# A change to a kernel

A Trainium2 kernel in raw Bass. Each change is traced through the code before it is run; then its result is given, and at the end why.

## The inputs

From the reference program:

~~~python
kernel_name = 'mk_perceiver_d1_seqx_r4_7f30c4'
~~~

The reference program's inputs, by name, type and shape:

~~~text
x: float32 [16, 64, 256]
ctx_1024: float32 [16, 1024, 256]
L0_xattn_cos: float32 [1024, 32]
L0_xattn_sin: float32 [1024, 32]
L0_xattn_ln_lat_g: float32 [256]
L0_xattn_ln_lat_b: float32 [256]
L0_xattn_ln_ctx_g: float32 [256]
L0_xattn_ln_ctx_b: float32 [256]
L0_xattn_Wq: float32 [256, 1024]
L0_xattn_Wkv: float32 [256, 2048]
L0_xattn_Wo: float32 [1024, 256]
L0_xattn_bo: float32 [256]
L0_attn_Wqkv: float32 [768, 256]
L0_attn_bqkv: float32 [768]
L0_attn_Wout: float32 [256, 256]
L0_attn_bout: float32 [256]
L0_attn_proj: float32 [16, 16, 64]
L0_ffn_Wg: float32 [256, 8]
L0_ffn_W1: float32 [8, 256, 1024]
L0_ffn_b1: float32 [8, 1024]
L0_ffn_W2: float32 [8, 1024, 256]
L0_ffn_b2: float32 [8, 256]
~~~

## The kernel

This version passes the check below. Parts that the changes do not touch are left out, as marked.

~~~python
from contextlib import ExitStack
import numpy as np
import concourse.bass as bass
from concourse import mybir
F32 = mybir.dt.float32
F32R = mybir.dt.float32r
U32 = mybir.dt.uint32
I32 = mybir.dt.int32
ALU = mybir.AluOpType
ACT = mybir.ActivationFunctionType
P = 128
B, N, D = 16, 64, 256
S = 1024
H, DH = 16, 64
HALF = DH // 2
INNER = H * DH
KC = D // P
PAIRS = H // 2
ST = S // P
TOK = B * N
TT = TOK // P
STEPS = B * PAIRS
QUADS = STEPS // 4
HT = ST // 2
HALF_S = S // 2
TILES = B * ST
# ... lines 27 to 32 left out
E = 8
# ... lines 34 to 40 left out
AH, AD, AM = 16, 16, 64
# ... lines 42 to 44 left out
def build(nc, x, ctx_1024, cos, sin, lat_g, lat_b, ctx_g, ctx_b, Wq, Wkv, Wo, bo, Wqkv, bqkv, Wout, bout, proj,
          Wg, W1, b1, W2, b2, out):
    with ExitStack() as ctx:
        def sem(name):
            return ctx.enter_context(nc.semaphore(name))
        def sb(name, shape, dt=F32, scope=ctx):
            return scope.enter_context(nc.sbuf_tensor(name, shape, dt))
        ident = sb("ident", [P, P])
        consts = sb("consts", [P, 8])
        vecs = sb("vecs", [P, 4, KC])
        bcol = sb("bcol", [P, KC, HALF])
        l_parts = sb("l_parts", [P, 4])
        g_last = sb("g_last", [P, 1])
        bst = sb("bst", [P, 2, 6])
        mv = sb("mv", [P, 2, 2])
        ve = sb("ve", [P, 2])
        rstd = sb("rstd", [P, 2])
# ... lines 62 to 78 stand in the diff
        before = sb("before", [P, TT + 1, E])
        numbers = sb("numbers", [P, 1])
        wg = sb("wg", [P, KC, E])
        cvec = sb("cvec", [P, 2])
        xattn = ctx.enter_context(ExitStack())
# ... lines 84 to 86 left out
        ctab = sb("ctab", [P, S], F32, xattn)
        stab = sb("stab", [P, S], F32, xattn)
        ct = sb("ct", [P, 3, 2, KC, HALF_S], F32R, xattn)
        xc = sb("xc", [P, 3, 2, HT, D], F32R, xattn)
        with ExitStack() as first:
# ... lines 92 to 97 left out
            xl_st6 = sb("xl_st6", [P, TT, 6], F32, first)
            xl_mom = sb("xl_mom", [P, TT, 2], F32, first)
            xl_vpe = sb("xl_vpe", [P, TT], F32, first)
# ... lines 101 to 110 left out
        kw = sb("kw", [P, 2, S], F32, xattn)
        kr = sb("kr", [P, 2, S], F32, xattn)
# ... lines 113 to 175 left out
        wo = sb("wo", [P, PAIRS, D], F32, lin)
# ... lines 177 to 185 left out
        w2_hi, w2_lo, h_lo = (w2_hi_0, w2_hi_1), (w2_lo_0, w2_lo_1), (h_lo_0, h_lo_1)
        xs = sb("xs", [P, XB, D + 2], F32, lin)
        gb2 = sb("gb2", [P, 2, D], F32, lin)
# ... lines 189 to 194 stand in the diff
        psK, psS = flat[:, 0:1024], flat[:, 1024:2048]
        psZ, psT, psO = (bank[:, 4], bank[:, 6]), bank[:, 5], (bank[:, 5, D:D + 4 * N], bank[:, 7, 0:4 * N])
        heads = bank[:, 2:4].rearrange("p h (t n) -> p h t n", n=N)
# ... lines 198 to 203 left out
        vec2_ld, wout_ld, misc_ld, b2_ld, proj_ld = (sem(n) for n in ("vec2_ld", "wout_ld", "misc_ld", "b2_ld", "proj_ld"))
# ... lines 205 to 213 left out
        vbd_ones = sem("vbd_ones")
# ... lines 215 to 229 left out
        xl_nmr_done, xl_norm_act = sem("xl_nmr_done"), sem("xl_norm_act")
        latT_ps, latT_done, latT_dve = sem("latT_ps"), sem("latT_done"), sem("latT_dve")
# ... lines 232 to 239 stand in the diff
        s_ps, exp_done, clamp_done, p_hi_done, p_lo_done = sem("s_ps"), sem("exp_done"), sem("clamp_done"), sem("p_hi_done"), sem("p_lo_done")
        z_ps, zt_done, o_ps, o_half, o_sum, o_done = (
            sem(n) for n in ("z_ps", "zt_done", "o_ps", "o_half", "o_sum", "o_done"))
        part_hi_done, part_lo_done, h_split = sem("part_hi_done"), sem("part_lo_done"), sem("h_split")
        y_ps, y_done, bo_ld, x2_ld, xbo_done = (sem(n) for n in ("y_ps", "y_done", "bo_ld", "x2_ld", "xbo_done"))
        def wait(eng, s, count):
            if count > 0:
                eng.wait_ge(s, count)
        def there(j):
            return 0 <= j < STEPS
        def due(j, first):
            return j >= first and (j - first) % 4 == 0 and (j - first) // 4 < QUADS
        def expert_of(eng, g):
# ... lines 253 to 258 stand in the diff
            return [j % PAIRS // 4 * 4 + j % 2 * 2 + a for a in range(2)]
        def last_key(h):
            return h // 2 * PAIRS + 5 + h % 2 * 2
        def step_part(whole, j):
            return whole[:, j // 2 % 2, j % 2].rearrange("p t c -> p (t c)")
        def quad_cols(n):
            return n // 2 * N, n % 2 * 4
        def hT(g, f):
            return raw[:, 1, g % 2 * 4 + f // 2, f % 2 * ROWS:(f % 2 + 1) * ROWS]
# ... lines 268 to 289 left out
        def _(sp):
            def context(b, i):
                tiles = slice(2 * i, 2 * i + 2)
                sp.dma_start(raw[:, b % 2, tiles], ctx_1024[b].rearrange("(p t) d -> p t d", t=ST)[:, tiles]).then_inc(ctx_ld[i], 16)
            sp.dma_start(cs_raw[:, 0], cos.rearrange("(p t) i -> p t i", t=ST)).then_inc(cs_ld, 16)
            sp.dma_start(cs_raw[:, 1], sin.rearrange("(p t) i -> p t i", t=ST)).then_inc(cs_ld, 16)
            for i in range(2):
                half = slice(i * TT // 2, (i + 1) * TT // 2)
# ... lines 298 to 302 left out
            for i in range(ST // 2):
                context(0, i)
            sp.dma_start(wk_raw[:], kv[:, :, 0:INNER]).then_inc(wk_ld, 16)
            sp.dma_start(wv[:], kv[:, :, INNER:2 * INNER]).then_inc(wv_ld, 16)
            sp.dma_start(w_last[:], Wkv[D - 1, INNER:2 * INNER].partition_broadcast(P)).then_inc(w_last_ld, 16)
            sp.dma_start(g_last[:], ctx_g[D - 1:D].partition_broadcast(P)).then_inc(w_last_ld, 16)
            sp.wait_ge(latT_ps, TT)
            for i in range(ST // 2):
# ... lines 311 to 330 stand in the diff
                    wait(sp, o_done, n)
                    sp.dma_start(l_parts[:], zt[P - 1:P, KC - 1].rearrange("o (p e) -> o p e", e=4)).then_inc(lsum_ld, 16)
                if due(j, 7):
                    n = (j - 7) // 4
                    sp.wait_ge(o_sum, 2 * n + 2)
                    sp.dma_start(l_rows.rearrange("q h (p e) -> (q h p) e", e=4), l_parts[:]).then_inc(lsum_ld, 16)
                if due(j, 8):
                    n = (j - 8) // 4
                    sp.wait_ge(lsum_ld, 64 * n + 32)
                    for h in range(2):
                        sp.dma_start(lsum[h * DH:(h + 1) * DH, :].rearrange("p (q c) -> p q c", q=2), l_rows[:, h].partition_broadcast(DH)).then_inc(lsum_ld, 16)
# ... lines 342 to 351 stand in the diff
            for i in range(2):
                sp.dma_start(wv[P - 1:P, KC - 1, i * 512:(i + 1) * 512], bias_rows[HALF * i:HALF * i + 1, :]).then_inc(bias_ld, 16)
            for j in range(STEPS + 5):
                step(j)
                if ST <= j < ST + AH:
                    h = j - ST
                    r = h % 8 * AD
                    if h == 0:
                        sp.wait_ge(feat_w_zero, 1)
                    sp.dma_start(feat_w[r:r + AD, h // 8, h % 2 * AM:(h % 2 + 1) * AM], proj[h]).then_inc(proj_ld, 16)
                if j in (STEPS - 14, STEPS - 12):
# ... lines 363 to 380 stand in the diff
                    sp.dma_start(wo[:, half], Wo.rearrange("(g p) n -> p g n", p=P)[:, half]).then_inc(wo_ld, 16)
            sp.wait_ge(ku_done, 2 * STEPS)
            sp.dma_start(v_bias[:], bqkv[2 * D:3 * D].partition_broadcast(P)).then_inc(misc_ld, 16)
# ... lines 384 to 386 left out
            def accumulate_from(t):
                sp.wait_ge(x2_done, t + 1)
                sp.dma_start(acc[t * P:(t + 1) * P, :], raw[:, 0, t]).then_inc(acc_st, 16)
# ... lines 390 to 396 left out
            sp.dma_start(b2_all[:], b2.partition_broadcast(P)).then_inc(b2_ld, 16)
# ... lines 398 to 402 left out
            def rows_in(g):
                at = sp.value_load(group_at[0:1, g:g + 1], min_val=0, max_val=E * TOK)
# ... lines 405 to 436 left out
        def _(pool):
# ... lines 438 to 443 left out
            pool.iota(fill[:, D:D + 1], [[1, 1]], base=TOK, channel_multiplier=1, allow_small_or_imprecise_dtypes=True).then_inc(fill_done, 1)
            pool.wait_ge(consts_done, 1)
# ... lines 446 to 457 stand in the diff
                pool.wait_ge(xl_stats, (c + 1) * TT // 2)
                pool.tensor_tensor(xl_vpe[:, t], xl_mom[:, t, 1], eps, ALU.add).then_inc(xl_var, 1)
                pool.wait_ge(xl_var, 3 * c + 1)
                pool.tensor_tensor(xl_sum[:, t], xl_vpe[:, t], eps, ALU.mult).then_inc(xl_var, 1)
                pool.wait_ge(xl_var, 3 * c + 2)
                pool.tensor_tensor(xl_vpe[:, t], xl_sum[:, t], xl_mom[:, t, 1], ALU.add).then_inc(xl_var, 1)
                pool.wait_ge(xl_var, 3 * c + 3)
                pool.tensor_tensor(xl_rsd[:, t], xl_vpe[:, t], consts[:, 2:3].to_broadcast([P, TT // 2]), ALU.pow).then_inc(xl_rstd, 1)
                pool.wait_ge(xl_rstd, c + 1)
                pool.tensor_tensor(xl_sum[:, t], xl_mom[:, t, 0], xl_rsd[:, t], ALU.mult).then_inc(xl_nmr_done, 1)
                pool.wait_ge(xl_nmr_done, 2 * c + 1)
                pool.tensor_scalar(xl_nmr[:, t], xl_sum[:, t], -1.0, None, ALU.mult).then_inc(xl_nmr_done, 1)
            def step(j):
                if there(j + 1):
                    i = (j + 1) % 2
                    pool.wait_ge(ku_done, 2 * (j + 2))
                    if j >= 0:
# ... lines 475 to 485 stand in the diff
                    pool.wait_ge(x_hi_done, j + 5)
                    pool.tensor_tensor(xc[:, n, 1, t, 0:D - 1], raw[:, (j + 4) // ST % 2, (j + 4) % ST, 0:D - 1], xc[:, n, 0, t, 0:D - 1].bitcast(F32),
                                       ALU.subtract).then_inc(x_lo_done, 1)
            def constants():
# ... lines 490 to 494 left out
                pool.wait_ge(mask_done, 1)
                pool.affine_select(out=square[:], in_=square[:], compare_op=ALU.is_ge, fill=0.0, base=0,
# ... lines 497 to 510 stand in the diff
                pool.wait_ge(l_var[c], t + 1)
                pool.tensor_tensor(rsd[:, c, t:t + 1], vpe[:, c, t:t + 1], cvec[:, 0:1], ALU.pow).then_inc(l_rstd[c], 1)
            def output_bias(t):
                if t == 0:
                    pool.wait_ge(bo_ld, 32)
                pool.wait_ge(xn_done[0], t + 1)
                pool.tensor_tensor(raw[:, 0, t], raw[:, 0, t], bout_all[:], ALU.add).then_inc(x1b_done, 1)
# ... lines 518 to 553 left out
        def _(act):
            for f, tab in enumerate((ctab, stab)):
                act.wait_ge(tab_ps, f + 1)
                act.copy(tab[:], (psK, psS)[f]).then_inc(tab_done, 1)
            act.wait_ge(tab_ps, 3)
            act.copy(vecs[:].rearrange("p v k -> p (v k)"), psZ[0][:, 0:4 * KC]).then_inc(vec_done, 1)
            def lat_turned(t):
                act.wait_ge(latT_ps, t + 1)
                for k in range(1 if t < TT // 2 else KC):
                    last = act.activation(latT[:, k, t * P:(t + 1) * P], lat_bank(t, k), ACT.Identity,
                                          bias=vecs[:, 1, k:k + 1], scale=vecs[:, 0, k:k + 1])
                last.then_inc(latT_done, 1)
            def key_weights(k):
                act.wait_ge(wk_ld, 16)
                act.copy(wk_hi[:, k], wk_raw[:, k]).then_inc(wk_hi_done, 1)
            def biases():
                act.wait_ge(bias_ps, 1)
                act.copy(bias_rows[:], bank[0:DH, 4, :]).then_inc(bias_done, 1)
            def step(j):
                if there(j):
# ... lines 574 to 584 stand in the diff
                    if due(j, 5 + c):
                        n = (j - 5 - c) // 4
                        act.wait_ge(z_ps, 4 * n + 3 + c)
                        wait(act, o_ps, n)
                        if n == 0:
                            act.wait_ge(wv_done, 2)
                        if c == KC - 1:
                            wait(act, lsum_ld, 64 * n)
                        act.copy(zt[:, c], psZ[c]).then_inc(zt_done, 1)
                if due(j, 7):
                    n = (j - 7) // 4
                    act.wait_ge(o_ps, n + 1)
                    wait(act, o_done, n)
                    act.copy(o_part[:], psO[1]).then_inc(o_half, 1)
                if there(j):
                    act.wait_ge(clamp_done, j + 1)
                    wait(act, z_ps, j // 2 * 2 - 2)
                    act.copy(step_part(p_hi, j), pr[:]).then_inc(p_hi_done, 1)
                if there(j + 4):
                    n, t = tile_at(j + 4)
                    act.wait_ge(xhat_done, j + 5)
                    if t == 0 and j + 4 >= 3 * HT:
# ... lines 607 to 623 stand in the diff
                act.wait_ge(q_ps, PAIRS * c + g + 1)
                act.copy(qo[:, g, c * 512:(c + 1) * 512], q_bank(g, c)).then_inc(q_act, 1)
            def latents_high(u):
                act.wait_ge(latT_done, TT // 2 + u + 1)
                act.copy(lat_part(0, u), latT[:, :, (TT // 2 + u) * P:(TT // 2 + u + 1) * P]).then_inc(part_hi_done, 1)
            def latents_normalised(t):
                act.wait_ge(xl_nmr_done, 2 * (t // (TT // 2)) + 2)
                act.activation(xl[:, t], xl[:, t], ACT.Identity, bias=xl_nmr[:, t:t + 1], scale=xl_rsd[:, t:t + 1]).then_inc(xl_norm_act, 1)
# ... lines 632 to 636 left out
            act.copy(bcol[:], vecs[:, 3].unsqueeze(2).to_broadcast([P, KC, HALF])).then_inc(vec_done, 1)
# ... lines 638 to 640 left out
            for n in range(PAIRS // 2):
                act.copy(wq_high(n), wq_raw[:, :, n * 2 * P:(n + 1) * 2 * P]).then_inc(part_hi_done, 1)
# ... lines 643 to 772 left out
        def _(dve):
# ... lines 774 to 784 left out
            for t in range(TT):
                if t % (TT // 2) == 0:
                    dve.wait_ge(x_ld[t // (TT // 2)], 16)
                dve.bn_stats(xl_st6[:, t], xl[:, t]).then_inc(xl_bn, 1)
                dve.wait_ge(xl_bn, t + 1)
                dve.bn_aggr(xl_mom[:, t], xl_st6[:, t]).then_inc(xl_stats, 1)
            dve.wait_ge(xl_rstd, 1)
            for t in range(2):
                dve.tensor_scalar(xl[:, t], xl[:, t], xl_mom[:, t, 0:1], xl_rsd[:, t:t + 1], ALU.subtract, ALU.mult).then_inc(xl_norm, 1)
            dve.wait_ge(vec_done, 1)
            for u in range(TT // 2):
                dve.wait_ge(latT_ps, u + 1)
                dve.tensor_scalar(latT[:, 1, u * P:(u + 1) * P], lat_bank(u, 1), vecs[:, 0, 1:2], vecs[:, 1, 1:2], ALU.mult, ALU.add).then_inc(latT_dve, 1)
            def key_weights(k):
                dve.wait_ge(wk_ld, 16)
                dve.wait_ge(wk_hi_done, k + 1)
                dve.tensor_tensor(wk_lo[:, k], wk_raw[:, k], wk_hi[:, k].bitcast(F32), ALU.subtract).then_inc(wk_lo_done, 1)
            def value_weights(k):
                rows = slice(0, P if k == 0 else P - 1)
# ... lines 804 to 833 stand in the diff
                    dve.tensor_scalar(pr[:], pr[:], LOW, HIGH, ALU.max, ALU.min).then_inc(clamp_done, 1)
            def outputs(j):
                if due(j, 7):
                    n = (j - 7) // 4
                    dve.wait_ge(o_half, n + 1)
                    dve.tensor_tensor(o_part[:], psO[0], o_part[:], ALU.add).then_inc(o_sum, 1)
                    dve.wait_ge(lsum_ld, 64 * n + 16)
                    dve.reciprocal(l_parts[:], l_parts[:]).then_inc(o_sum, 1)
            def divided(j):
                if due(j, 9):
                    n = (j - 9) // 4
                    at, g = quad_cols(n)
                    dve.wait_ge(o_sum, 2 * n + 1)
                    dve.wait_ge(lsum_ld, 64 * n + 64)
                    dve.tensor_tensor(qo[:, g:g + 4, at:at + N], o_part[:].rearrange("p (g n) -> p g n", n=N),
                                      lsum[:].rearrange("p (g n) -> p g n", n=N), ALU.mult).then_inc(o_done, 1)
            def weights_low(j):
                if there(j):
                    dve.wait_ge(p_hi_done, j + 1)
                    wait(dve, z_ps, j // 2 * 2 - 2)
                    dve.tensor_tensor(step_part(p_lo, j), pr[:], step_part(p_hi, j).bitcast(F32), ALU.subtract).then_inc(p_lo_done, 1)
            def keys_turned(j, a):
                if there(j + 2):
                    i, f = j % 2, (j + 2) % 4 // 2
                    cols, places = slice(a * 512, (a + 1) * 512), slice(f * HALF_S, (f + 1) * HALF_S)
# ... lines 859 to 872 stand in the diff
                counted(j)
                moments_taken(j)
                clamped(j)
                keys_turned(j, 0)
# ... lines 877 to 882 stand in the diff
                if t % 2 == 0:
# ... lines 884 to 891 stand in the diff
                dve.tensor_tensor(wq_low(n), wq_raw[:, :, n * 2 * P:(n + 1) * 2 * P], wq_high(n).bitcast(F32), ALU.subtract).then_inc(part_lo_done, 1)
            def latents_low(u):
                dve.wait_ge(part_hi_done, PAIRS // 2 + u + 1)
                dve.tensor_tensor(lat_part(1, u), latT[:, :, (TT // 2 + u) * P:(TT // 2 + u + 1) * P], lat_part(0, u).bitcast(F32),
                                  ALU.subtract).then_inc(part_lo_done, 1)
# ... lines 897 to 926 left out
            def values(t):
# ... lines 928 to 931 left out
                for b in range(2):
                    rows, at = slice(b * N, (b + 1) * N), b * (AD + 1)
# ... lines 934 to 995 left out
            def constants():
# ... lines 997 to 1006 left out
                dve.tensor_scalar(group_full[:], iota[:, 0:TOK // ROWS], float(ROWS), float(ROWS), ALU.mult, ALU.add)
                for k in range(TOPK):
                    dve.scalar_tensor_tensor(out=xn_all[:, k, :, D], in0=iota[:, 0:TT], scalar=float(P), in1=numbers[:].to_broadcast([P, TT]),
                                             op0=ALU.mult, op1=ALU.add)
            for j in range(STEPS):
                step(j)
                if j == 2:
                    dve.wait_ge(q_ps, 2 * PAIRS)
# ... lines 1015 to 1017 left out
                if j == 3:
                    dve.wait_ge(bias_ps, 1)
# ... lines 1020 to 1029 stand in the diff
            projected(0)
            projected(1)
            normalise(0, 0)
# ... lines 1033 to 1036 left out
            def group_experts(rows_of, thresholds, op, first, n, done, early=None):
                k = TOK // ROWS
                ranks = iota[:, 0:n].unsqueeze(2).to_broadcast([P, n, E])
                dve.tensor_tensor(n_over[:], rows_of.unsqueeze(2).to_broadcast([P, E, k]), thresholds[:].unsqueeze(1).to_broadcast([P, E, k]),
                                  op).then_inc(count_done, 1)
                dve.wait_ge(count_done, done + 1)
                dve.tensor_reduce(n_exp[:, 0], n_over[:], mybir.AxisListType.X, ALU.add).then_inc(count_done, 1)
                dve.wait_ge(count_done, done + 2)
                if early is not None:
                    dve.tensor_tensor(n_exp[:, 0], n_exp[:, 0], early, ALU.add).then_inc(count_done, 1)
# ... lines 1047 to 1200 left out
        def _(pe):
# ... lines 1202 to 1222 left out
            def scores(j):
                if there(j):
                    pe.wait_ge(kr_done, j + 1)
                    wait(pe, exp_done, j)
                    at = j // PAIRS * N
                    for t in range(HT):
                        for a, g in enumerate(pairs_of(j)):
                            for c in range(2):
                                cols = slice(a * 512 + t * P + c * N, a * 512 + t * P + (c + 1) * N)
                                for h in range(2):
                                    rows = slice(h * DH, (h + 1) * DH)
                                    last = pe.matmul(heads[c * N:(c + 1) * N, h, t * 2 + a], kr[rows, j % 2, cols], qo[rows, g, at:at + N],
                                                     start=True, stop=True)
                    last.then_inc(s_ps, 1)
            def keys(j):
                if there(j):
                    h = half_of(j)
                    for a, g in enumerate(pairs_of(j)):
                        w = slice(g * P, (g + 1) * P)
                        wait(pe, ku_done, 2 * (j - 1) + a + 1)
                        if a == 0:
                            pe.wait_ge(ct_lo_done, HT * (h + 1))
                        parts = [(l, r, k) for k in range(KC) for l, r in ((wk_hi, 0), (wk_hi, 1), (wk_lo, 0))]
                        for m, (l, r, k) in enumerate(parts):
# ... lines 1247 to 1257 stand in the diff
            def sums(j):
                if there(j):
# ... lines 1260 to 1262 left out
                    cols = slice(c * P, (c + 1) * P)
                    pe.wait_ge(p_lo_done, 2 * h + 2)
                    pe.wait_ge(x_lo_done, HT * (h // 4 * 2 + f + 1))
                    if f == 0:
                        wait(pe, zt_done, 2 * (n - 1) + c + 1)
                    if j == 0:
                        pe.wait_ge(consts_done, 1)
                        pe.wait_ge(q_act, 2 * PAIRS - 1)
                    if slot_ == 2:
                        pe.wait_ge(consts_done, 2)
                    parts = [(t, l, r) for t in range(HT) for l, r in ((0, p_hi), (1, p_hi), (0, p_lo))]
                    for m, (t, l, r) in enumerate(parts):
                        last = pe.matmul(psZ[c], xc[:, slot_, l, t, cols], r[:, i, :, t], start=(f == 0 and m == 0), stop=(f == 1 and m == len(parts) - 1),
                                         skip_group_check=True)
                    last.then_inc(z_ps, 1)
            def outputs(j):
                if due(j, 7):
# ... lines 1280 to 1288 stand in the diff
                    if n == 0:
                        pe.wait_ge(wv_done, 2)
                        pe.wait_ge(bias_ld, 32)
                        pe.wait_ge(q_act, 2 * PAIRS)
                    for i in range(4):
                        g = quad_cols(n)[1] + i
                        for k in range(KC):
                            for r in range(2):
                                rows = slice(r * DH, (r + 1) * DH)
                                for h in range(2):
                                    last = pe.matmul(psO[r][h * DH:(h + 1) * DH, i * N:(i + 1) * N], wv[rows, k, g * P + h * DH:g * P + (h + 1) * DH],
                                                     zt[rows, k, (i // 2 * 4 + h * 2 + i % 2) * N:(i // 2 * 4 + h * 2 + i % 2 + 1) * N], start=(k == 0), stop=(k == KC - 1))
# ... lines 1301 to 1362 left out
            pe.wait_ge(q_act, 2 * PAIRS - 3)
# ... lines 1364 to 1368 left out
            def weights_turned(n):
                if n:
                    pe.wait_ge(lw_done, n)
                if n == 0:
                    pe.wait_ge(vec_done, 3)
                    pe.wait_ge(wout_ld, 64)
                if n in (2, 5):
                    pe.wait_ge(wqkv_ld[n // 5], 16)
                for k in range(KC):
                    w, c = (wout_raw, n) if n < 2 else (wqkv_raw, n - 2)
                    last = pe.transpose(psT[:, k * P:(k + 1) * P], w[:, c, k * P:(k + 1) * P], ident[:])
# ... lines 1380 to 1386 stand in the diff
                    weights_turned(j - STEPS + 7)
                if STEPS - 5 <= j <= STEPS:
                    if due(j, 7):
                        pe.wait_ge(o_sum, (j - 7) // 4 * 2 + 1)
                    weights_turned(j - STEPS + 7)
            def project_heads(t, first, end):
                if first == 0 and t == 0:
                    pe.wait_ge(ku_done, 2 * STEPS)
# ... lines 1395 to 1452 left out
            def products(t):
                pe.wait_ge(f_done, 2 * (t + 1))
                for g in range(APAIRS):
                    for b in range(2):
                        for h in range(2):
                            rows, cols = slice(h * AM, (h + 1) * AM), slice(b * N, (b + 1) * N)
# ... lines 1459 to 1646 left out
~~~

## The check

Each version is built for the chip and then run in the instruction-level simulator with its race detector on. The run must end, and the outputs must be finite and agree with the reference within bounds. A version can fail by a data race, a semaphore race, a deadlock, NaN or inf, wrong values, a read of memory that it has not written, or a refusal by the build. The simulator fills memory that was never written with NaN and refuses most reads of bytes that still belong to an earlier tile.

## Change 1, to the kernel above

~~~diff
--- before.py
+++ after.py
@@ -62,17 +62,18 @@
         shift = sb("shift", [P, 2])
         raw = sb("raw", [P, 2, ST, D])
         fill = sb("fill", [P, D + 2])
+        with ExitStack() as turning:
+            xt = sb("xt", [P, D // HALF, HT, HALF], F32, turning)
+            ctf = sb("ctf", [P, KC, HALF_S], F32, turning)
         wout_raw = sb("wout_raw", [P, KC, D])
         bo_all = sb("bo_all", [P, D])
-        with ExitStack() as turning:
-            ctf = sb("ctf", [P, KC, P], F32, turning)
         bout_all = sb("bout_all", [P, D])
+        with ExitStack() as middle:
+            vbd = sb("vbd", [P, 2, AH, 2 * (AD + 1)], F32, middle)
+        h_lo_0 = sb("h_lo_0", [P, 2 * AH * 2 * (AD + 1)], F32R)
         vec_rows2 = sb("vec_rows2", [E * FT + 4, P])
         vecs2 = sb("vecs2", [P, E * FT + 4])
         feat_w = sb("feat_w", [P, 2, P])
-        with ExitStack() as middle:
-            vbd = sb("vbd", [P, 2, AH, 2 * (AD + 1)], F32, middle)
-        h_lo_0 = sb("h_lo_0", [P, 2 * AH * 2 * (AD + 1)], F32R)
         square = sb("square", [P, P])
         ones = sb("ones", [P, P])
         iota = sb("iota", [P, GT])
@@ -189,6 +190,7 @@
         ys = sb("ys", [P, 2, D], F32, lin)
         x_slots = nc.dram_tensor("x_slots", [E * TOK + ROWS, D + 2], F32, kind="Internal").ap()
         l_rows = nc.dram_tensor("l_rows", [2, 2, P], F32, kind="Internal").ap()
+        x_turned = nc.dram_tensor("x_turned", [KC, P, HALF_S], F32, kind="Internal").ap()
         acc = out.rearrange("b n d -> (b n) d")
         bank = ctx.enter_context(nc.psum_tensor("bank", [P, 8, 512], F32))
         flat = bank[:].rearrange("p a b -> p (a b)")
@@ -232,8 +234,8 @@
         wk_hi_done, wk_lo_done = sem("wk_hi_done"), sem("wk_lo_done")
         crep_done, tab_ps, tab_done = sem("crep_done"), sem("tab_ps"), sem("tab_done")
         q_ps, q_act = sem("q_ps"), sem("q_act")
-        bn_done, stats_done, var_done, rstd_done, shift_done, xhat_done = (
-            sem(n) for n in ("bn_done", "stats_done", "var_done", "rstd_done", "shift_done", "xhat_done"))
+        stats_done, rstd_done, shift_done, xhat_done = (sem(n) for n in ("stats_done", "rstd_done", "shift_done", "xhat_done"))
+        xt_done, xt_moved = sem("xt_done"), sem("xt_moved")
         xT_ps, ctf_done, ct_hi_done, ct_lo_done, x_hi_done, x_lo_done = sem("xT_ps"), sem("ctf_done"), sem("ct_hi_done"), sem("ct_lo_done"), sem("x_hi_done"), sem("x_lo_done")
         k_ps, kw_done, ku_done, kr_done = sem("k_ps"), sem("kw_done"), sem("ku_done"), sem("kr_done")
         sw_ld = [sem(f"sw_ld{i}") for i in range(2)]
@@ -253,6 +255,10 @@
             return eng.value_load(group_expert[0:1, g:g + 1], min_val=0, max_val=E - 1)
         def tile_at(n):
             return n // HT % 3, n % HT
+        def tile_cols(whole, t):
+            return whole.rearrange("p k (i t s) -> p k i t s", t=HT, s=HALF)[:, :, :, t]
+        def by_tile(whole):
+            return whole.rearrange("p (t i s) -> p t i s", t=HT, s=HALF)
         def half_of(j):
             return 2 * (j // PAIRS) + j % 4 // 2
         def pairs_of(j):
@@ -311,20 +317,28 @@
                 context(1, i)
             sp.wait_ge(fill_done, 2)
             sp.dma_start(x_slots[E * TOK:, :], fill[:]).then_inc(fill_st, 16)
-            for r in range(KC):
-                for h in range(2):
-                    sp.dma_start(wout_raw[:, r, h * P:(h + 1) * P].rearrange("p (g d) -> p g d", d=AD),
-                                 Wout[r * P:(r + 1) * P, :].rearrange("p (g h d) -> p h g d", h=2, d=AD)[:, h]).then_inc(wout_ld, 16)
             sp.dma_start(vec_rows2[0:E * FT, :], b1.rearrange("e (f p) -> (e f) p", p=P)).then_inc(vec2_ld, 16)
             sp.dma_start(vec_rows2[E * FT:, :], bqkv[0:2 * D].rearrange("(r p) -> r p", p=P)).then_inc(vec2_ld, 16)
             sp.dma_start(wg[:], Wg.rearrange("(k p) e -> p k e", p=P)).then_inc(misc_ld, 16)
             def step(j):
+                if due(j, 1) and (j + 7) // 4 < 2 * B:
+                    h = (j + 7) // 4
+                    sp.wait_ge(xt_done, HT * (h - 1))
+                    wait(sp, xt_moved, 80 * (h - 2))
+                    for i in range(4):
+                        sp.dma_start(x_turned[:, :, i * P:(i + 1) * P].rearrange("c (k p) s -> p (c k) s", p=HALF),
+                                     xt[i * HALF:(i + 1) * HALF].rearrange("p k t s -> p k (t s)")).then_inc(xt_moved, 16)
                 if there(j + 2):
                     i = j % 2
                     sp.wait_ge(kw_done, 2 * (j + 3))
                     for r in range(4):
                         to, of = r * HALF, (r ^ 1) * HALF
                         sp.dma_start(ksw[to:to + HALF, i], kw[of:of + HALF, i]).then_inc(sw_ld[i], 16)
+                if due(j, 1) and (j + 7) // 4 < 2 * B:
+                    h = (j + 7) // 4
+                    sp.wait_ge(xt_moved, 80 * (h - 2) + 64)
+                    wait(sp, ct_lo_done, HT * h)
+                    sp.dma_start(ctf[:], x_turned.rearrange("c p s -> p c s")).then_inc(xt_moved, 16)
                 if due(j, 6):
                     n = (j - 6) // 4
                     sp.wait_ge(zt_done, 2 * n + 2)
@@ -342,10 +356,13 @@
                 if there(j):
                     o = j % 2 * N
                     sp.dma_start(x_slots[j * N:(j + 1) * N, :], fill[o:o + N, :]).then_inc(fill_st, 16)
-                if j >= 0 and j % 2 == 0 and j // PAIRS + 2 < B:
-                    sp.wait_ge(xT_ps, j + 2)
-                    sp.wait_ge(x_lo_done, j + 2)
-                    context(j // PAIRS + 2, j % PAIRS // 2)
+                if j >= -2 and j % 2 == 0 and (j + 2) // PAIRS + 2 < B:
+                    if j + 2 < ST:
+                        sp.wait_ge(xT_ps, j + 4)
+                    else:
+                        sp.wait_ge(xt_done, j + 4 - ST)
+                    sp.wait_ge(x_lo_done, j + 4)
+                    context((j + 2) // PAIRS + 2, (j + 2) % PAIRS // 2)
             for j in range(-2, 0):
                 step(j)
             sp.wait_ge(bias_done, 1)
@@ -363,18 +380,20 @@
                     i = (j - STEPS + 14) // 2
                     half = slice(i * TT // 2, (i + 1) * TT // 2)
                     sp.wait_ge(x_lo_done, TILES - 2 * ST + (i + 1) * HT)
-                    sp.wait_ge(xT_ps, TILES - 2 * ST + (i + 1) * HT)
+                    sp.wait_ge(xt_done, TILES - 3 * ST + (i + 1) * HT)
                     sp.dma_start(raw[:, 0, half], x.rearrange("b n d -> (b n) d").rearrange("(t p) d -> p t d", p=P)[:, half]).then_inc(x2_ld, 16)
-                if j == STEPS - 13:
+                if j == STEPS - 10:
+                    for r in range(KC):
+                        for h in range(2):
+                            sp.dma_start(wout_raw[:, r, h * P:(h + 1) * P].rearrange("p (g d) -> p g d", d=AD),
+                                         Wout[r * P:(r + 1) * P, :].rearrange("p (g h d) -> p h g d", h=2, d=AD)[:, h]).then_inc(wout_ld, 16)
                     sp.dma_start(bo_all[:], bo.partition_broadcast(P)).then_inc(bo_ld, 16)
+                    sp.dma_start(bout_all[:], bout.partition_broadcast(P)).then_inc(bo_ld, 16)
                 if j in (STEPS - 9, STEPS - 6):
                     i = (j - STEPS + 9) // 3
                     sp.wait_ge(x_lo_done, TILES - ST + 3 * (i + 1))
-                    sp.wait_ge(xT_ps, TILES - ST + 3 * (i + 1))
+                    sp.wait_ge(xt_done, TILES - 2 * ST + 3 * (i + 1))
                     sp.dma_start(wqkv_raw[:, 3 * i:3 * i + 3], Wqkv.rearrange("(r p) c -> p r c", p=P)[:, 3 * i:3 * i + 3]).then_inc(wqkv_ld[i], 16)
-                if j == STEPS - 7:
-                    sp.wait_ge(ct_lo_done, TILES)
-                    sp.dma_start(bout_all[:], bout.partition_broadcast(P)).then_inc(bo_ld, 16)
                 if j in (STEPS - 5, STEPS - 4):
                     half = slice((j - STEPS + 5) * PAIRS // 2, (j - STEPS + 6) * PAIRS // 2)
                     sp.wait_ge(z_ps, STEPS - PAIRS)
@@ -446,12 +465,6 @@
             pool.memset(feat_w[:], 0.0).then_inc(feat_w_zero, 1)
             pool.memset(cvec[:, 0:1], -0.5)
             pool.memset(cvec[:, 1:2], EPS)
-            pool.memset(vbd[:], 0.0).then_inc(vbd_ones, 1)
-            pool.wait_ge(vbd_ones, 1)
-            for b in range(2):
-                at = b * (AD + 1) + AD
-                pool.memset(vbd[b * N:(b + 1) * N, :, :, at:at + 1], 1.0).then_inc(vbd_ones, 1)
-                pool.wait_ge(vbd_ones, b + 2)
             for c in range(2):
                 t = slice(c * TT // 2, (c + 1) * TT // 2)
                 eps = consts[:, 3:4].to_broadcast([P, TT // 2])
@@ -475,11 +488,11 @@
                         pool.wait_ge(clamp_done, j + 1)
                     pool.wait_ge(sw_ld[i], ((j + 1) // 2 + 1) * 64)
                     pool.tensor_tensor(kr[:, i], kr[:, i], ksw[:, i], ALU.add).then_inc(kr_done, 1)
-                if there(j + 11) and j + 11 >= ST:
-                    i = (j + 11) % 2
-                    pool.wait_ge(stats_done, j + 12)
-                    pool.tensor_tensor(ve[:, i:i + 1], mv[:, i, 1:2], consts[:, 3:4], ALU.add).then_inc(var_done, 1)
-                    pool.wait_ge(var_done, j + 12)
+                if there(j + 13) and j + 13 >= ST:
+                    i = (j + 13) % 2
+                    pool.wait_ge(stats_done, 2 * (j + 14))
+                    pool.tensor_tensor(ve[:, i:i + 1], mv[:, i, 1:2], consts[:, 3:4], ALU.add).then_inc(rstd_done, 1)
+                    pool.wait_ge(rstd_done, 2 * (j + 13) + 1)
                     pool.tensor_tensor(rstd[:, i:i + 1], ve[:, i:i + 1], consts[:, 2:3], ALU.pow).then_inc(rstd_done, 1)
                 if there(j + 4):
                     n, t = tile_at(j + 4)
@@ -497,14 +510,22 @@
                                    pattern=[[1, P]], channel_multiplier=-1).then_inc(mask_done, 1)
             for c in range(2):
                 t = slice(c * ST // 2, (c + 1) * ST // 2)
-                pool.wait_ge(stats_done, (c + 1) * ST // 2)
+                pool.wait_ge(stats_done, (c + 1) * ST)
                 pool.wait_ge(xl_norm_act, (2, 6)[c])
-                pool.tensor_tensor(xl_vpe[:, t], xl_mom[:, t, 1], consts[:, 3:4].to_broadcast([P, ST // 2]), ALU.add).then_inc(var_done, ST // 2)
-                pool.wait_ge(var_done, (c + 1) * ST // 2)
+                pool.tensor_tensor(xl_vpe[:, t], xl_mom[:, t, 1], consts[:, 3:4].to_broadcast([P, ST // 2]), ALU.add).then_inc(rstd_done, ST // 2)
+                pool.wait_ge(rstd_done, (2 * c + 1) * ST // 2)
                 pool.tensor_tensor(xl_rsd[:, t], xl_vpe[:, t], consts[:, 2:3].to_broadcast([P, ST // 2]), ALU.pow).then_inc(rstd_done, ST // 2)
             constants()
-            for j in range(-4, STEPS):
+            for j in range(-5, STEPS):
                 step(j)
+                if j == STEPS - 8:
+                    pool.wait_ge(ct_lo_done, TILES)
+                    pool.memset(vbd[:], 0.0).then_inc(vbd_ones, 1)
+                    pool.wait_ge(vbd_ones, 1)
+                    for b in range(2):
+                        at = b * (AD + 1) + AD
+                        pool.memset(vbd[b * N:(b + 1) * N, :, :, at:at + 1], 1.0).then_inc(vbd_ones, 1)
+                        pool.wait_ge(vbd_ones, b + 2)
             def moment_scale(c, t):
                 pool.wait_ge(l_stats[c], t + 1)
                 pool.tensor_tensor(vpe[:, c, t:t + 1], mom[:, c, t, 1:2], cvec[:, 1:2], ALU.add).then_inc(l_var[c], 1)
@@ -574,11 +595,11 @@
                     act.wait_ge(s_ps, j + 1)
                     wait(act, p_lo_done, j)
                     act.activation(pr_by_head, heads_by_tile, ACT.Exp, scale=SCALE).then_inc(exp_done, 1)
-                if there(j + 10) and j + 10 >= ST:
-                    i = (j + 10) % 2
-                    x_ = raw[:, (j + 10) // ST % 2, (j + 10) % ST]
-                    act.wait_ge(shift_done, j + 11 - ST)
-                    if j + 10 == ST:
+                if there(j + 12) and j + 12 >= ST:
+                    i = (j + 12) % 2
+                    x_ = raw[:, (j + 12) // ST % 2, (j + 12) % ST]
+                    act.wait_ge(shift_done, j + 13 - ST)
+                    if j + 12 == ST:
                         act.wait_ge(xhat_done, ST)
                     act.activation(x_, x_, ACT.Identity, bias=shift[:, i:i + 1], scale=rstd[:, i:i + 1]).then_inc(xhat_done, 1)
                 for c in range(KC):
@@ -607,17 +628,25 @@
                         h = (j + 4) // HT - 3
                         act.wait_ge(z_ps, h // 2 * PAIRS + h % 2 * 2 + 6)
                     act.copy(xc[:, n, 0, t, 0:D - 1], raw[:, (j + 4) // ST % 2, (j + 4) % ST, 0:D - 1]).then_inc(x_hi_done, 1)
-                if there(j + 9):
+                if 0 <= j + 9 < ST:
                     n, t = tile_at(j + 9)
                     act.wait_ge(xT_ps, j + 10)
-                    wait(act, ct_lo_done, j + 9)
                     for k in range(KC):
-                        last = act.activation(ctf[:, k], psT[:, k * P:(k + 1) * P], ACT.Identity, bias=vecs[:, 3, k:k + 1], scale=vecs[:, 2, k:k + 1])
+                        last = act.activation(tile_cols(ctf[:], t)[:, k], psT[:, k * P:(k + 1) * P].rearrange("p (i s) -> p i s", s=HALF), ACT.Identity,
+                                              bias=vecs[:, 3, k:k + 1], scale=vecs[:, 2, k:k + 1])
                     last.then_inc(ctf_done, 1)
-                    if t == 0 and j + 9 >= 3 * HT:
-                        act.wait_ge(k_ps, 2 * last_key((j + 9) // HT - 3) + 2)
                     act.wait_ge(ctf_done, j + 10)
-                    act.copy(ct[:, n, 0, :, t * P:(t + 1) * P], ctf[:]).then_inc(ct_hi_done, 1)
+                    act.copy(tile_cols(ct[:, n, 0], t), tile_cols(ctf[:], t)).then_inc(ct_hi_done, 1)
+                if due(j, 2) and (j + 6) // 4 < 2 * B:
+                    h = (j + 6) // 4
+                    act.wait_ge(xt_moved, 80 * (h - 1))
+                    for k in range(KC):
+                        last = act.activation(ctf[:, k], ctf[:, k], ACT.Identity, bias=vecs[:, 3, k:k + 1], scale=vecs[:, 2, k:k + 1])
+                    last.then_inc(ctf_done, 1)
+                    if h >= 3:
+                        act.wait_ge(k_ps, 2 * last_key(h - 3) + 2)
+                    act.wait_ge(ctf_done, ST + h - 1)
+                    act.copy(ct[:, h % 3, 0], ctf[:]).then_inc(ct_hi_done, HT)
                 if j >= STEPS - 8:
                     late_turns(j)
             def queries(g, c):
@@ -804,30 +833,36 @@
                 dve.scalar_tensor_tensor(out=wv[rows, k], in0=wv[rows, k], scalar=vecs[rows, 2, k:k + 1], in1=w_last[rows, :],
                                          op0=ALU.mult, op1=ALU.subtract).then_inc(wv_done, 1)
             def normalised(j):
-                if 0 <= j + 10 < ST:
-                    n = j + 10
-                    dve.wait_ge(rstd_done, n + 1)
+                for n in range(max(j + 11, 0) if j > -10 else 0, min(j + 12, ST)):
+                    dve.wait_ge(rstd_done, (n // HT + 1) * ST)
                     dve.tensor_scalar(raw[:, 0, n], raw[:, 0, n], xl_mom[:, n, 0:1], xl_rsd[:, n:n + 1], ALU.subtract, ALU.mult).then_inc(xhat_done, 1)
             def shifts(j):
-                if ST <= j + 10 and there(j + 10):
-                    i = (j + 10) % 2
-                    dve.wait_ge(rstd_done, j + 11)
-                    if j + 10 >= ST + 2:
-                        dve.wait_ge(xhat_done, j + 9)
+                if ST <= j + 12 and there(j + 12):
+                    i = (j + 12) % 2
+                    dve.wait_ge(rstd_done, 2 * (j + 13))
+                    if j + 12 >= ST + 2:
+                        dve.wait_ge(xhat_done, j + 11)
                     dve.scalar_tensor_tensor(out=shift[:, i:i + 1], in0=mv[:, i, 0:1], scalar=-1.0, in1=rstd[:, i:i + 1],
                                              op0=ALU.mult, op1=ALU.mult).then_inc(shift_done, 1)
             def counted(j):
-                if ST <= j + 11 and there(j + 11):
-                    n = j + 11
+                if ST <= j + 13 and there(j + 13):
+                    n = j + 13
                     b, t = n // ST, n % ST
                     if t % 2 == 0:
                         dve.wait_ge(ctx_ld[t // 2], 16 * (b + 1))
-                    dve.bn_stats(bst[:, n % 2], raw[:, b % 2, t]).then_inc(bn_done, 1)
+                    dve.bn_stats(bst[:, n % 2], raw[:, b % 2, t]).then_inc(stats_done, 1)
             def moments_taken(j):
+                if ST <= j + 13 and there(j + 13):
+                    i = (j + 13) % 2
+                    dve.wait_ge(stats_done, 2 * (j + 13) + 1)
+                    dve.bn_aggr(mv[:, i], bst[:, i]).then_inc(stats_done, 1)
+            def blocks_turned(j):
                 if ST <= j + 11 and there(j + 11):
-                    i = (j + 11) % 2
-                    dve.wait_ge(bn_done, j + 12)
-                    dve.bn_aggr(mv[:, i], bst[:, i]).then_inc(stats_done, 1)
+                    n = j + 11
+                    dve.wait_ge(xhat_done, n + 1)
+                    if n % HT == 0:
+                        wait(dve, xt_moved, 80 * (n // HT - 3) + 64)
+                    dve.transpose(xt[:, :, n % HT], raw[:, n // ST % 2, n % ST].rearrange("p (k s) -> p k s", s=HALF)).then_inc(xt_done, 1)
             def clamped(j):
                 if there(j):
                     dve.wait_ge(exp_done, j + 1)
@@ -859,14 +894,18 @@
                     dve.wait_ge(k_ps, 2 * (j + 2) + a + 1)
                     if a == 0:
                         wait(dve, s_ps, j + 1)
-                    dve.tensor_tensor(kw[:, i, cols], psK[:, cols], stab[:, places], ALU.mult).then_inc(kw_done, 1)
-                    dve.tensor_tensor(kr[:, i, cols], psK[:, cols], ctab[:, places], ALU.mult).then_inc(ku_done, 1)
+                    keys_ = psK[:, cols].rearrange("p (i t s) -> p t i s", t=HT, s=HALF)
+                    dve.tensor_tensor(by_tile(kw[:, i, cols]), keys_, by_tile(stab[:, places]), ALU.mult).then_inc(kw_done, 1)
+                    dve.tensor_tensor(by_tile(kr[:, i, cols]), keys_, by_tile(ctab[:, places]), ALU.mult).then_inc(ku_done, 1)
             def context_low(j):
-                if there(j + 9):
+                if 0 <= j + 9 < ST:
                     n, t = tile_at(j + 9)
-                    cols = slice(t * P, (t + 1) * P)
                     dve.wait_ge(ct_hi_done, j + 10)
-                    dve.tensor_tensor(ct[:, n, 1, :, cols], ctf[:], ct[:, n, 0, :, cols].bitcast(F32), ALU.subtract).then_inc(ct_lo_done, 1)
+                    dve.tensor_tensor(tile_cols(ct[:, n, 1], t), tile_cols(ctf[:], t), tile_cols(ct[:, n, 0], t).bitcast(F32), ALU.subtract).then_inc(ct_lo_done, 1)
+                if due(j, 2) and (j + 6) // 4 < 2 * B:
+                    h = (j + 6) // 4
+                    dve.wait_ge(ct_hi_done, HT * (h + 1))
+                    dve.tensor_tensor(ct[:, h % 3, 1], ctf[:], ct[:, h % 3, 0].bitcast(F32), ALU.subtract).then_inc(ct_lo_done, HT)
             def step(j):
                 normalised(j)
                 shifts(j)
@@ -877,6 +916,7 @@
                 keys_turned(j, 1)
                 outputs(j)
                 weights_low(j)
+                blocks_turned(j)
                 divided(j)
                 context_low(j)
             for t in range(ST):
@@ -884,8 +924,8 @@
                     dve.wait_ge(ctx_ld[t // 2], 16)
                 if t % HT == 0:
                     dve.wait_ge(xl_nmr_done, 2 * (t // HT) + 2)
-                dve.bn_stats(xl_st6[:, t], raw[:, 0, t]).then_inc(bn_done, 1)
-                dve.wait_ge(bn_done, t + 1)
+                dve.bn_stats(xl_st6[:, t], raw[:, 0, t]).then_inc(stats_done, 1)
+                dve.wait_ge(stats_done, 2 * t + 1)
                 dve.bn_aggr(xl_mom[:, t], xl_st6[:, t]).then_inc(stats_done, 1)
             def query_weights_low(n):
                 dve.wait_ge(part_hi_done, n + 1)
@@ -1020,10 +1060,10 @@
                     dve.wait_ge(bias_done, 2)
                     value_weights(0)
                     value_weights(1)
-                if STEPS - 10 <= j < STEPS - 2:
-                    t = j - STEPS + 10
+                if STEPS - 8 <= j < STEPS:
+                    t = j - STEPS + 8
                     if t == 0:
-                        dve.wait_ge(bo_ld, 16)
+                        dve.wait_ge(bo_ld, 32)
                         dve.wait_ge(x2_ld, 32)
                     dve.tensor_tensor(raw[:, 0, t], raw[:, 0, t], bo_all[:], ALU.add).then_inc(xbo_done, 1)
             dve.wait_ge(xbo_done, TT)
@@ -1247,11 +1287,9 @@
                             last = pe.matmul(psK[:, a * 512:(a + 1) * 512], l[:, k, w], ct[:, h % 3, r, k], start=(m == 0), stop=(m == len(parts) - 1))
                         last.then_inc(k_ps, 1)
             def turn_context(j):
-                if there(j):
+                if 0 <= j < ST:
                     pe.wait_ge(xhat_done, j + 1)
                     wait(pe, ctf_done, j)
-                    if due(j - 9, 7):
-                        pe.wait_ge(o_sum, (j - 16) // 4 * 2 + 1)
                     for k in range(KC):
                         last = pe.transpose(psT[:, k * P:(k + 1) * P], raw[:, j // ST % 2, j % ST, k * P:(k + 1) * P], ident[:])
                     last.then_inc(xT_ps, 1)
@@ -1280,9 +1318,9 @@
                     n = (j - 7) // 4
                     pe.wait_ge(zt_done, 2 * n + 2)
                     wait(pe, o_sum, 2 * n - 1)
-                    if j + 8 < TILES:
-                        pe.wait_ge(ctf_done, j + 9)
-                    else:
+                    if n == 0:
+                        pe.wait_ge(ctf_done, ST)
+                    if j >= STEPS - 8:
                         pe.wait_ge(lw_done, min(j - STEPS + 7, 8))
                     if j == STEPS + 3:
                         pe.wait_ge(xnT_done, 1)
@@ -1380,7 +1418,7 @@
                 last.then_inc(lw_ps, 1)
             def late_turns(j):
                 if j == STEPS - 8:
-                    pe.wait_ge(ct_lo_done, TILES)
+                    pe.wait_ge(o_sum, (j - 8) // 4 * 2 + 1)
                     pe.wait_ge(vec2_ld, 32)
                     pe.transpose(psT[:, 0:E * FT + 4], vec_rows2[:], ident[0:E * FT + 4, 0:E * FT + 4]).then_inc(tab_ps, 1)
                 if j in (STEPS - 7, STEPS - 6):
~~~

### Trace

**Step 1. Hunks in order.**
- Layout: `xt` and a larger `ctf` in `turning`, ahead of `wout_raw`, `bo_all`, `bout_all`, `vbd`/`h_lo_0`.
- DRAM `x_turned`. Semaphores `xt_done`, `xt_moved` in; `bn_done`, `var_done` out.
- Helpers `tile_cols`, `by_tile`.
- SP: Wout load moved; round trip xt → x_turned → ctf; `context` two steps earlier; x2 and wqkv guards; bo and bout after step 118.
- Pool: `vbd` memsets moved to j=120; variance on `rstd_done`; tile index j+13; start −5.
- ACT: xhat j+12; per-tile ctf only below ST; half-wide ctf afterwards.
- DVE: moments earlier, `blocks_turned`, permuted psK reads, half-wide low part, bo add at 120..127.
- PE: eight context turns only; psT/psO waits changed.

**Step 2. Addresses.** xt is 8·4·32·4 = 4096 bytes and ctf is 2·512·4 = 4096. wout_raw, bo_all and bout_all take 2048+1024+1024 = 4096, exactly xt. vbd is 2·16·34·4 = 4352, and h_lo_0 is equal, covering ctf. The two scratch buffers lie inside the 8448 bytes that the later tensors already need, so no growth results. vec_rows2 lies above them.

**Step 3. Do late tensors strike live scratch?** The last SP transfer has h=31, at j=117. It waits `xt_moved` ≥ 80·29+64, so all four reads of xt have landed. Wout, bo and bout are issued after step 118. For vbd, Pool waits `ct_lo_done` ≥ 128. The count is 8 + 30·4 = 128, reached after DVE's h=31 subtract at j=118. Both aliases close.

**Step 4. Is the transposition the right permutation?** DVE transposes 32×32 blocks, so xt[32i+r, k, t, s] = raw[32i+s, 32k+r]. SP writes it at row 32(k mod 4)+r of chunk k//4, column 128i+32t+s. The `(c k)` grouping has strides 65536 and 16384, with four k per c, so it merges. `tile_cols` uses the same (i t s) order for the first eight tiles. In `keys_turned`, psK is read as t,i,s, and tables and outputs are written t,i,s contiguous, so kr has tile-major columns as `scores` expects. Three free dimensions fit the three-pattern tensor_tensor layout. Each SBUF slice of the DMA steps partitions in dim 0 only, as the Trainium skill's DMA page requires. The values agree. The 3-D fp32 operand of `dve.transpose` is divisible into 32-blocks; the Trainium skill gives 32×32 blocks but does not say more about the builder's form.

**Step 5. Round-trip semaphores.** For h=2, j=1: `xt_done` ≥ 4 covers tiles 8..11; four DMAs give 64; the load waits 64 and `ct_lo_done` ≥ 8, then gives 80. ACT waits 80. For h=3, j=5: SP waits 80 before rewriting x_turned, so the DRAM read is finished. DVE writes tile 12 only at ≥ 64. A middle h=16 (j=57): xt_done 60, moved 1120, then 1184, ct_lo_done 64. h=31: xt_done 120, moved 2320. Every wait asks for the full sum of the four xt DMAs or of all five, the reload is issued only after SP's own wait for the 64, and the next batch begins only after 80(h−1); partial increments cannot meet a wait.

**Step 6. Was ctf left unguarded in the first eight tiles?** The wait on `ct_lo_done` was removed, and tile 4 uses tile 0's columns again. ACT's tile 4 waits xT_ps ≥ 5; PE's turn 4 waits xhat_done ≥ 5; DVE normalises tile 4 at j=−7. DVE read tile 0's ctf at j=−9. Generally tile n is normalised at n−11 and tile n−4 read at n−13. DVE is a strict FIFO, so the chain orders the reuse. At j=−10 the loop takes tiles 0 and 1, then one per step through tile 7 at −4. The prologue's range is left out; this expects −10.

**Step 7. Merged counters.** Setup gives stats_done 16; Pool waits 8 and 16. Its rstd_done goes 4, 8, 12, 16; the second wait is 12, and DVE waits 8 or 16. For tile 8: bn_stats 17, aggregate 18, Pool waits 18, add 17, pow 18; shift waits 18. For tile 127: 255 and 256 in both. `rstd` slot reuse at tile 10 (Pool j=−3): Pool at −4 waited x_hi_done ≥ 1, which ACT issues after xhat 8. Shift reuse waits xhat_done through tile n−2. Both slots stay ordered.

**Step 8. Context loads.** SP j=−2 loads batch 2 over tiles 0,1, waiting xT_ps 2 and x_lo_done 2. At j=6 the tiles are 8,9 and xt_done ≥ 2 covers them. Could ctx_ld mix batches 1 and 2? SP at −2 already waited kw_done ≥ 2, and DVE's key work at −2 follows `counted` of tile 11, hence the observed ctx_ld[0] ≥ 32. The last load has j+2=110 and tiles 110,111, requiring xt_done 104. The x2 loads wait xt_done 108 and 112, through tiles 115 and 119. wqkv waits 115 and 118, through tiles 122 and 125. All are exact.

**Step 9. Cycles.** ACT at j=2 needs SP step 1, which needs DVE step 1's kw, DVE step 0's xt tile 11, and ct_lo_done 8 from DVE −2. DVE at 2 reaches `context_low` after its keys. Generic: DVE j needs Pool j−1, which needs SP j−2, which needs DVE j−2. Key 10 needs half 3, ready at DVE 6, while keys(10) already waits for DVE 7's ku_done. Slot reuse for h=5 at ACT 14 waits key 13, consumed at DVE 11. No edge points forward.

**Step 10. psT and psO share bank 5.** PE outputs at n=0 wait ctf_done 8, so ACT's last psT read is over; no context turn follows. At j=120 PE waits o_sum 57, after DVE read psO[0] for n=28. Outputs at 123, 127, 131 wait lw_done 2, 6, 8. The transposes therefore meet no concurrent reader of bank 5.

**Step 11. Late adds.** bo_ld reaches 32 from both loads and DVE waits 32 at j=120; x2_ld 32 too. xbo_done still reaches 8, at j=127. vbd's ones follow its zeroing by `vbd_ones` waits; the consumers' waits are left out.

**Step 12. Weighing.** No printed line gives a fault. The riskiest new access is ACT's tile-4 write over tile 0's ctf columns, closed by `dve.wait_ge(ct_hi_done, j + 10)` at j=−9 preceding tile 4's xhat_done, which `pe.wait_ge(xhat_done, j + 1)` consumes. The remaining doubt is the builder's acceptance of the 3-D transpose and the unseen loop ranges. The forecast is a pass.

Verdict before the run: it passes the check (chance of passing: 81 in 100).

### Result

The version passed the check. It also gave the right result on a Trainium2 chip.

## Why change 1 passed

A near version deadlocked:

~~~text
DeadlockException: Deadlock detected!
simulate(): machine quiescent with 37 timeline(s) still parked — deadlock:
  core 0 I-11825: parked on SemWait { wait: SyncWait { sync_type: semaphore, id: 226, ant_name: Some("ctf_done"), wait_mode: sem_ge_imm, wait_value: Some(6), wait_reg: None }, receive_overhead_ns: 29 }
  core 0 I-2385: parked on SemWait { wait: SyncWait { sync_type: semaphore, id: 229, ant_name: Some("x_hi_done"), wait_mode: sem_ge_imm, wait_value: Some(1), wait_reg: None }, receive_overhead_ns: 35 }
[cut]
~~~

From that version to this one:

~~~diff
--- before.py
+++ after.py
@@ -834,6 +834,5 @@
                                          op0=ALU.mult, op1=ALU.subtract).then_inc(wv_done, 1)
             def normalised(j):
-                if 0 <= j + 10 < ST:
-                    n = j + 10
+                for n in range(max(j + 11, 0) if j > -10 else 0, min(j + 12, ST)):
                     dve.wait_ge(rstd_done, (n // HT + 1) * ST)
                     dve.tensor_scalar(raw[:, 0, n], raw[:, 0, n], xl_mom[:, n, 0:1], xl_rsd[:, n:n + 1], ALU.subtract, ALU.mult).then_inc(xhat_done, 1)
~~~

The tightest place is the start of the context pipeline. At `j = -4`, ACT handles tile 8 and executes `act.wait_ge(xhat_done, ST)`, so tiles 0 to 7 must be normalised before ACT reaches that step's `ctf_done`, `ct_hi_done` and `x_hi_done` increments.

In the near version DVE normalises tile `j + 10`, so tile 7 comes at `j = -3`. Before that, DVE's `context_low(-4)` waits for `ct_hi_done` 6, which ACT gives later in its step -4. ACT waits for DVE step -3, and DVE waits for ACT step -4.

The message fits. The parked `ctf_done` 6 is likely PE's turn of tile 6, and `x_hi_done` 1 is likely Pool at `j = -4`. The lines it prints do not include the ACT and DVE pair.

The passing loop `range(max(j + 11, 0) if j > -10 else 0, min(j + 12, ST))` takes tiles 0 and 1 at -10, if the prologue starts there (its start is left out), and tile 7 at -4. `normalised(j)` stands first in DVE's `step`, ahead of `context_low(j)`, so `xhat_done` reaches 8 in time. The rule comes from the code: an in-order stream must issue an increment before any wait that depends on it.

The trace in hindsight. The forecast was right. Step 6 worked out the deciding schedule, tile 7 at j=-4, but used it only for reuse of `ctf` columns. Step 9 looked for cycles in the steady state and never set ACT's `act.wait_ge(xhat_done, ST)` against DVE's `ct_hi_done` 6 wait, so the startup cycle was not closed. Step 12 named the tile-4 write as riskiest instead. Step 6 took the prologue start of -10 as a guess, its range being left out, and step 11 left the `vbd` consumers to unseen lines. The result settles the builder's acceptance of the 3-D transpose and the unseen loop ranges for this version.

To carry over. When one engine's pipeline offset is moved earlier, check the boundary wait between prologue and steady state: every increment it counts must stand, in the other engine's order, before any wait that depends on the moved step.
